# A change to a kernel

A Trainium2 kernel in raw Bass. Each change is traced through the code before it is run; then its result is given, and at the end why.

## The inputs

From the reference program:

~~~python
kernel_name = 'mk_xattn_seq_d4_seqx_r4_14c2b4'
~~~

The reference program's inputs, by name, type and shape:

~~~text
x: float32 [8, 256, 512]
ctx_2048: float32 [8, 256, 512]
mask_BxS2_ik0: int32 [8, 256]
L0_xattn_ln1_w: float32 [512]
L0_xattn_ln1_b: float32 [512]
L0_xattn_ln2_w: float32 [512]
L0_xattn_ln2_b: float32 [512]
L0_xattn_maa_x: float32 [512]
L0_xattn_maa_w1: float32 [512, 160]
L0_xattn_maa_w2: float32 [5, 32, 512]
L0_xattn_maa_stack: float32 [1, 5, 512]
L0_xattn_time_decay: float32 [512]
L0_xattn_td_w1: float32 [512, 64]
L0_xattn_td_w2: float32 [64, 512]
L0_xattn_u: float32 [32, 16, 1]
L0_xattn_Wr: float32 [512, 512]
L0_xattn_Wk: float32 [512, 512]
L0_xattn_Wv: float32 [512, 512]
L0_xattn_Wg: float32 [512, 512]
L0_xattn_Wo: float32 [512, 512]
L0_xattn_gn_w: float32 [512]
L0_xattn_gn_b: float32 [512]
L0_xattn_ffn_maa_k: float32 [512]
L0_xattn_ffn_maa_r: float32 [512]
L0_xattn_Wfk: float32 [512, 512]
L0_xattn_Wfr: float32 [512, 512]
L0_xattn_Wfv: float32 [512, 512]
L1_xattn_q_w: float32 [512, 512]
L1_xattn_q_b: float32 [512]
L1_xattn_kv_w: float32 [512, 1024]
L1_xattn_kv_b: float32 [1024]
L1_xattn_out_w: float32 [512, 512]
L1_xattn_out_b: float32 [512]
L1_xattn_postnorm_w: float32 [512]
L1_xattn_mlp_w1: float32 [512, 2048]
L1_xattn_mlp_b1: float32 [2048]
L1_xattn_mlp_w2: float32 [2048, 512]
L1_xattn_mlp_b2: float32 [512]
L2_xattn_ln1_w: float32 [512]
L2_xattn_ln1_b: float32 [512]
L2_xattn_ln2_w: float32 [512]
L2_xattn_ln2_b: float32 [512]
L2_xattn_maa_x: float32 [512]
L2_xattn_maa_w1: float32 [512, 160]
L2_xattn_maa_w2: float32 [5, 32, 512]
L2_xattn_maa_stack: float32 [5, 512]
L2_xattn_time_decay: float32 [512]
L2_xattn_decay_w1: float32 [512, 64]
L2_xattn_decay_w2: float32 [64, 512]
L2_xattn_faaaa: float32 [32, 16]
L2_xattn_Wr: float32 [512, 512]
L2_xattn_Wk: float32 [512, 512]
L2_xattn_Wv: float32 [512, 512]
L2_xattn_Wg: float32 [512, 512]
L2_xattn_Wo: float32 [512, 512]
L2_xattn_gn_w: float32 [512]
L2_xattn_gn_b: float32 [512]
L2_xattn_ffn_maa_k: float32 [512]
L2_xattn_ffn_maa_r: float32 [512]
L2_xattn_ffn_Wk: float32 [512, 512]
L2_xattn_ffn_Wr: float32 [512, 512]
L2_xattn_ffn_Wv: float32 [512, 512]
L3_xattn_w_q: float32 [512, 512]
L3_xattn_w_k: float32 [512, 512]
L3_xattn_w_v: float32 [512, 512]
L3_xattn_w_o: float32 [512, 512]
L3_xattn_alpha: float32 []
~~~

## The kernel

This version passes the check below. Parts that the changes do not touch are left out, as marked.

~~~python
import numpy as np
from contextlib import ExitStack
import concourse.bass as bass
from concourse import mybir
F32 = mybir.dt.float32
F32R = mybir.dt.float32r
I32 = mybir.dt.int32
ALU = mybir.AluOpType
ACT = mybir.ActivationFunctionType
AX = mybir.AxisListType.X
P = 128
E = 512
NC = E // P
B = 8
T = 256
TT = T // P
S = 16
HT = P // S
DM = 32
DD = 64
NG = 16
EPS = 1e-5
(LN1W, LN1B, MAAX, MAAK, MAAW, MAAV, MAAR, MAAG, DECAY, BONUS,
 GNW, GNB, LN2W, LN2B, FMK, FMR) = range(16)
NPAR = 16
(A_XK, C_OT, A_XW, A_PK, C_GNT, A_XR, C_WO, A_PD1, A_XG, A_PD2, C_XT, A_PR, C_FR, A_XV, C_FK, A_PG,
 C_FV, A_CF, A_PV, F_XT, A_VT, F_W1) = range(22)
NJ = 22
IN_C = (C_OT, C_GNT, C_WO, C_XT, C_FR, C_FK, C_FV)
IN_F = (F_XT, F_W1)
MIXES = {A_XK: (0, 0, F_XT), A_XW: (1, 1, F_W1), A_XR: (3, 2, A_PK), A_XG: (4, 3, A_PD1), A_XV: (2, 4, A_PR)}
SLOTS = [[A_XK, C_OT], [A_XW, A_PK], [C_GNT, A_XR], [C_WO], [A_PD1, A_XG, A_PD2], [C_XT, A_PR], [C_FR],
         [A_XV], [C_FK], [A_PG], [C_FV], [A_CF], [A_PV], [F_XT], [A_VT], [F_W1]]
ON_POOL = (1, 3, 5, 7, 9, 11, 13)
def up_to(n, per, k):
    return n * per + k
def wait(eng, sem, value):
    if not (isinstance(value, int) and value <= 0):
        eng.wait_ge(sem, value)
def wait_apart(eng, s, sem, value):
    eng.wait_ge(sem, value)
    eng.nop().then_inc(s["parted"], 1)
def in_step(t, j):
    return 0 <= (t - 1 if j in IN_C else t + 2 if j in IN_F else t + 1) < B
class Step:
    def __init__(self, layer, t, u=None):
        tt = t if u is None else u * 2 + t
        self.first_t, self.t, self.parity = t, tt, t % 2
        self.wkv, self.behind = 0 <= t < B, in_step(t, C_OT)
        self.ahead, self.first = in_step(t, A_XK), in_step(t, F_XT)
        self.nb, self.nc = tt + B * layer, tt + (B * layer - 1)
        self.na, self.nf = tt + (B * layer + 1), tt + (B * layer + 2)
        self.steps = tt + (2 + (B + 3) * layer)
        made = [sum(in_step(i, j) for i in range(-2, t) for j in range(p, NJ, 2)) + B * layer * NJ // 2
                for p in range(2)]
        self.fills = [m if u is None else u * NJ + m for m in made]
        self.jobs = sum(made) if u is None else u * (2 * NJ) + sum(made)
    def job(self, j):
        return self.jobs + sum(in_step(self.first_t, i) for i in range(j + 1))
    def fills_before(self, j):
        return self.fills[j % 2] + sum(in_step(self.first_t, i) for i in range(j % 2, j, 2))
    def read(self, j):
        return self.fills_before(j) + 1
def pipeline(eng, layer, body):
    for t in (-2, -1, 0):
        body(Step(layer, t))
    with eng.Fori(0, 2) as u:
        body(Step(layer, 1, u))
        body(Step(layer, 2, u))
    for t in (5, 6, 7, 8):
        body(Step(layer, t))
def rwkv_layer(nc, layer, k, sems, w, x_src, x_dst):
    ident, stT, s0, selr, red, head8 = k["ident"], k["stT"], k["s0"], k["selr"], k["red"], k["head8"]
    tag = f"r{layer}_"
    with ExitStack() as ctx:
        def sb(name, shape, dt=F32):
            return ctx.enter_context(nc.sbuf_tensor(tag + name, shape, dt))
# ... lines 78 to 97 left out
        ext = sb("ext", [P, NC, T + 1])
        c0, c1, xr = (sb(n, [P, 1024]) for n in ("c0", "c1", "xr"))
        ext2 = sb("ext2", [P, NC, T + 1])
        th = sb("th", [P, 4, T])
# ... lines 102 to 107 left out
        hsum = small[:, 64:128]
        hvar = small[:, 128:192]
        hve = small[:, 192:256]
        hrs = small[:, 256:320]
        coef = small[:, 320:384]
        nhalf = k["nhalf"]
        def cm(x):
            return x[:, :].rearrange("p (c t) -> p c t", c=NC)
        def tm(x):
            return x[:, :].rearrange("p (s e) -> p s e", s=TT)
        D, V, O = k["D"], k["V"], k["O"]
        dcm = [d[:, :, :].rearrange("p b (c t) -> p (b c) t", t=T) for d in D]
        s = sems
        xs = x_src.rearrange("b (s p) e -> b p s e", p=P)
        xd = x_dst.rearrange("b (s p) e -> b p s e", p=P)
        def step_end(eng, st):
            eng.nop().then_inc(s["step_done"], 1)
            wait_apart(eng, s, s["step_done"], up_to(st.steps, 5, 5))
        def job_of(st, j):
            return D[j % 2], dcm[j % 2]
        with nc.Block() as block:
            @block.sync
            def _(sp):
                for dst, name in ((w1, "w1"), (td1, "td1"), (wk, "Wk"), (wv, "Wv"), (wr, "Wr"), (wg, "Wg"),
                                  (wo, "Wo"), (wfr, "Wfr"), (wfk, "Wfk"), (wfv, "Wfv")):
                    sp.dma_start(dst[:, :, :], w[name].rearrange("(c p) n -> p c n", p=P)).then_inc(s["weights"], 16)
                sp.dma_start(w2[:, :], w["w2"][0:P, :]).then_inc(s["weights"], 16)
                sp.wait_ge(s["zeros"], up_to(layer, 7, 2))
                sp.dma_start(w2g[0:DM, :], w["w2"][P:P + DM, :]).then_inc(s["weights"], 16)
                sp.dma_start(td2[0:DD, :], w["td2"]).then_inc(s["weights"], 16)
                sp.dma_start(par[:, :, :], w["par"]).then_inc(s["weights"], 16)
                sp.wait_ge(s["weights"], up_to(layer, 16 * 14, 16 * 14))
                def body(st):
                    if st.behind:
                        sp.dma_start(tm(xr), xs[st.t - 1]).then_inc(s["x_residual"], 16)
                        wait_apart(sp, s, s["x_new"], up_to(st.nc, 1, 1))
                        sp.dma_start(xd[st.t - 1], tm(xr)).then_inc(s["x_stored"], 16)
                    if st.first:
                        if st.ahead:
                            wait_apart(sp, s, s["dense"], st.job(A_CF))
                        sp.dma_start(tm(a0), xs[st.t + 2]).then_inc(s["x_loaded"], 16)
                        sp.wait_ge(s["x_loaded"], up_to(st.nf, 16, 16))
                    if st.behind:
                        sp.wait_ge(s["x_stored"], up_to(st.nc, 16, 16))
                    step_end(sp, st)
                pipeline(sp, layer, body)
            @block.tensor
            def _(pe):
                pe.wait_ge(s["weights"], up_to(layer, 16 * 14, 16 * 14))
                pe.wait_ge(s["zeros"], up_to(layer, 7, 7))
                def free(st, j):
                    wait(pe, s[f"free{j % 2}"], st.fills_before(j))
                    return job_of(st, j)
                def transposes_cm(dst, src):
                    for c in range(NC):
                        for tt in range(TT):
                            m = pe.transpose(dst[:, c, tt * P:(tt + 1) * P], src[:, tt, c * P:(c + 1) * P], ident[:, :])
                    return m
                def transposes_tm(dst, src):
                    for tt in range(TT):
                        for c in range(NC):
                            m = pe.transpose(dst[:, tt, c * P:(c + 1) * P], src[:, c, tt * P:(tt + 1) * P], ident[:, :])
                    return m
                def product_cm(dst, wt, x):
                    for o in range(NC):
                        for c in range(NC):
                            m = pe.matmul(dst[:, o, :], wt[:, c, o * P:(o + 1) * P], x[:, c, :],
                                          start=(c == 0), stop=(c == NC - 1))
                    return m
                def product_tm(dst, wt, x):
                    for tt in range(TT):
                        for c in range(NC):
                            m = pe.matmul(dst[:, tt, :], x[:, c, tt * P:(tt + 1) * P], wt[:, c, :],
                                          start=(c == 0), stop=(c == NC - 1))
                    return m
                def dense(st, j):
                    dt_, dc = free(st, j)
                    q = st.parity
                    if j == C_OT:
                        m = transposes_tm(dt_, oP)
                    elif j == C_GNT:
                        pe.wait_ge(s["gn_scaled"], up_to(st.nc, 1, 1))
                        m = transposes_cm(dc, tm(c1))
                    elif j == C_WO:
                        pe.wait_ge(s["gated"], up_to(st.nc, 1, 1))
                        m = product_tm(dt_, wo, cm(c0))
                    elif j == C_XT:
                        pe.wait_ge(s["normed2"], up_to(st.nc, 2, 2))
                        m = transposes_cm(dc, tm(c1))
                    elif j == C_FR:
                        pe.wait_ge(s["mix2"], up_to(st.nc, 8, 4))
                        m = product_tm(dt_, wfr, cm(c1))
# ... lines 200 to 205 left out
                    elif j == F_XT:
                        pe.wait_ge(s["normed1"], up_to(st.nf, 2, 2))
                        m = transposes_cm(dc, tm(m0))
                    elif j == F_W1:
                        pe.wait_ge(s["mix0"], up_to(st.nf, 4, 4))
                        for c in range(NC):
                            pe.matmul(dt_[:, 0, 0:T], w1[:, c, 0:P], cm(m0)[:, c, :], start=(c == 0), stop=(c == NC - 1))
# ... lines 213 to 244 left out
                def spread_v(st, g):
                    c, jg = g // 4, g % 4
                    for half in range(2):
                        n = 2 * g + half
                        if n >= 2:
                            pe.wait_ge(s["kv"], up_to(st.nb, 2 * NG, n - 1))
                        for i in range(2):
                            j = 4 * (2 * half + i) + jg
                            for part in (vhi, vlo):
                                m = pe.matmul(V[half][:, i * T:(i + 1) * T], selr[:, j, :], part[st.parity][:, c, :],
                                              start=(part is vhi), stop=(part is vlo))
                        m.then_inc(s["spread"], 1)
                def reduce_heads(st, g):
                    c, jg = g // 4, g % 4
                    if jg == 0 and c >= 2:
                        pe.wait_ge(s["o_read"], up_to(st.nb, NC, c - 1))
                    pe.wait_ge(s["rs"] if g not in ON_POOL else s["rs_pool"],
                               rs_value(st, g))
                    for q in range(4):
                        m = pe.matmul(O[c % 2][32 * q:32 * q + 32, 0:T], red[:, jg, :], state[g % 2][:, q, :],
                                      start=(jg == 0), stop=(jg == 3))
                    m.then_inc(s["reduced"], 1)
                def body(st):
                    if st.wkv:
                        spread_v(st, 0)
                    for g in range(NG):
                        if st.wkv and g >= 1:
                            spread_v(st, g)
                        for j in SLOTS[g]:
                            if in_step(st.first_t, j):
                                dense(st, j)
                        if st.wkv and g >= 1:
                            reduce_heads(st, g - 1)
                    if st.wkv:
                        reduce_heads(st, NG - 1)
                        pe.wait_ge(s["reduced"], up_to(st.nb, NG, NG))
                    pe.wait_ge(s["dense"], st.job(NJ - 1))
                    step_end(pe, st)
                pipeline(pe, layer, body)
            @block.scalar
            def _(act):
                act.wait_ge(s["weights"], up_to(layer, 16 * 14, 16 * 14))
                act.wait_ge(s["zeros"], up_to(layer, 7, 7))
                def dense(st, j):
                    dt_, dc = job_of(st, j)
                    q = st.parity
                    def made():
                        act.wait_ge(s["dense"], st.job(j))
# ... lines 293 to 313 left out
                    elif j == C_FR:
                        made()
                        act.wait_ge(s["mix2"], up_to(st.nc, 8, 8))
                        act.activation(tm(c0), dt_[:, :, :], ACT.Tanh, scale=0.5).then_inc(fr, 1)
                    elif j == C_FK:
                        made()
                        act.activation(cm(c1), dc, ACT.Relu).then_inc(fr, 1)
                        act.wait_ge(fr, st.read(j))
                        act.activation(c1[:, :], c1[:, :], ACT.Square).then_inc(s["kk"], 1)
                    elif j == F_W1:
                        made()
# ... lines 325 to 327 left out
                        act.activation(thg[0:DM, :], dt_[0:DM, 0, T:2 * T], ACT.Tanh).then_inc(s["tanh1"], 1)
                        act.wait_ge(s["tanh1"], up_to(st.nf, 5, 5))
                        act.nop().then_inc(fr, 1)
                    elif j == A_PK:
# ... lines 332 to 358 left out
                def wkv(st, g):
                    c, jg = g // 4, g % 4
                    if jg == 0:
                        if c >= 1:
                            act.wait_ge(s["scanned"], up_to(st.nb, NG, 4 * c))
                        act.activation(wrep[:, :, :], decay[st.parity][:, c:c + 1, 0:T].broadcast_to([P, 4, T]),
                                       ACT.Copy).then_inc(s["wrep"], 1)
                    if g >= 1:
                        act.wait_ge(s["scanned"], up_to(st.nb, NG, g))
                    act.activation(drive[:, :, 0:1],
                                   s0[:, bass.ds(st.t, 1), c, jg:S:4].rearrange("p a j -> p j a"),
                                   ACT.Copy).then_inc(s["s0_in"], 1)
                def read_o(st, c):
                    act.wait_ge(s["reduced"], up_to(st.nb, NG, 4 * c + 4))
                    if st.behind and c == 0:
                        act.wait_ge(s["hvar"], up_to(st.nc, 1, 1))
                    act.activation(oP[:, c, :], O[c % 2][:, 0:T], ACT.Copy).then_inc(s["o_read"], 1)
                def body(st):
                    for g in range(NG):
                        if st.wkv:
                            wkv(st, g)
                            if g % 4 == 1 and g >= 4:
                                read_o(st, g // 4 - 1)
                        for j in SLOTS[g]:
                            if in_step(st.first_t, j):
                                dense(st, j)
                    if st.wkv:
                        read_o(st, NC - 1)
                        act.wait_ge(s["o_read"], up_to(st.nb, NC, NC))
                    if st.first:
                        act.wait_ge(s["tanh1"], up_to(st.nf, 5, 5))
                    if st.ahead:
                        act.wait_ge(s["v_high"], up_to(st.na, 1, 1))
                    if st.behind:
                        act.wait_ge(s["kk"], up_to(st.nc, 1, 1))
                    step_end(act, st)
                pipeline(act, layer, body)
            @block.gpsimd
            def _(pool):
                pool.memset(w2g[:, :], 0.0).then_inc(s["zeros"], 1)
                pool.memset(td2[:, :], 0.0).then_inc(s["zeros"], 1)
                pool.memset(th[:, :, :], 0.0).then_inc(s["zeros"], 1)
                pool.memset(thg[:, :], 0.0).then_inc(s["zeros"], 1)
                pool.memset(td[:, :], 0.0).then_inc(s["zeros"], 1)
                pool.memset(decay[0][:, :, 0:1], 0.0).then_inc(s["zeros"], 1)
                pool.memset(decay[1][:, :, 0:1], 0.0).then_inc(s["zeros"], 1)
                def inverse_root(ssem, var, tmp, out, n, scale):
                    pool.tensor_scalar(tmp, var, scale, EPS, ALU.mult, ALU.add).then_inc(ssem, 1)
                    pool.wait_ge(ssem, up_to(n, 2, 1))
                    pool.tensor_tensor(out, tmp, nhalf[:, 0:tmp.shape[1]], ALU.pow).then_inc(ssem, 1)
                def dense(st, j):
                    q = st.parity
                    if j == C_GNT:
                        wait_apart(pool, s, s["hvar"], up_to(st.nc, 1, 1))
                        inverse_root(s["hrs"], hvar, hve, hrs, st.nc, 1.0 / S)
                        pool.wait_ge(s["hrs"], up_to(st.nc, 2, 2))
                        v = c1[:, :].rearrange("p (h j) -> p h j", j=S)
                        pool.tensor_tensor(v, v, hrs.unsqueeze(2).broadcast_to([P, TT * NC * HT, S]),
                                           ALU.mult).then_inc(s["gn_scaled"], 1)
                    elif j == C_WO:
                        _, mv, vare, rstd = norms["2"]
                        wait_apart(pool, s, s["moments2"], up_to(st.nc, 2, 2))
                        inverse_root(s["rstd2"], mv[:, :, 1], vare, rstd, st.nc, 1.0)
                    elif j in MIXES:
                        turn = MIXES[j][1]
                        pool.wait_ge(s["shift_mixed"], up_to(st.na, 20, 4 * turn + 4))
                        m = cm((m0, m1)[turn % 2])
                        pool.tensor_tensor(m, m, ext[:, :, 1:T + 1], ALU.add).then_inc(s["mixed"], 1)
                    elif j == A_PV:
                        pool.wait_ge(s["v_high"], up_to(st.na, 1, 1))
                        pool.tensor_tensor(vlo[1 - q][:, :, :], cm(m1), vhi[1 - q][:, :, :].bitcast(F32),
                                           ALU.subtract).then_inc(s["v_low"], 1)
                def wkv(st, g):
                    if g in ON_POOL:
                        c = g // 4
                        pool.wait_ge(s["scanned"], up_to(st.nb, NG, g + 1))
                        pool.tensor_tensor(state[g % 2][:, :, :], state[g % 2][:, :, :],
                                           rT[st.parity][:, c:c + 1, :].broadcast_to([P, 4, T]),
                                           ALU.mult).then_inc(s["rs_pool"], 1)
                def body(st):
                    for g in range(NG):
                        if st.wkv:
                            wkv(st, g)
                        if st.first and A_PV in SLOTS[g]:
                            _, mv, vare, rstd = norms["1"]
                            wait_apart(pool, s, s["moments1"], up_to(st.nf, 2, 2))
                            inverse_root(s["rstd1"], mv[:, :, 1], vare, rstd, st.nf, 1.0)
                        for j in SLOTS[g]:
                            if in_step(st.first_t, j):
                                dense(st, j)
                    if st.wkv:
                        pool.wait_ge(s["rs_pool"], up_to(st.nb, len(ON_POOL), len(ON_POOL)))
                    if st.ahead:
                        pool.wait_ge(s["v_low"], up_to(st.na, 1, 1))
                        pool.wait_ge(s["mixed"], up_to(st.na, 5, 5))
                    if st.behind:
                        pool.wait_ge(s["rstd2"], up_to(st.nc, 2, 2))
                    if st.first:
                        pool.wait_ge(s["rstd1"], up_to(st.nf, 2, 2))
                    step_end(pool, st)
                pipeline(pool, layer, body)
            @block.vector
            def _(dve):
                dve.wait_ge(s["weights"], up_to(layer, 16 * 14, 16 * 14))
                def moments(x, n, which):
                    stats, mv, _, rstd = norms[which]
                    for tt in range(TT):
                        dve.bn_stats(stats[:, tt, :], x[:, tt, :]).then_inc(s["stats" + which], 1)
                    for tt in range(TT):
                        wait_apart(dve, s, s["stats" + which], up_to(n, 2, tt + 1))
                        dve.bn_aggr(mv[:, tt, :], stats[:, tt, :]).then_inc(s["moments" + which], 1)
                def normalise(x, out, n, which):
                    stats, mv, _, rstd = norms[which]
                    dve.wait_ge(s["moments" + which], up_to(n, 2, 2))
                    dve.wait_ge(s["rstd" + which], up_to(n, 2, 2))
                    for tt in range(TT):
                        dve.tensor_scalar(out[:, tt, :], x[:, tt, :], mv[:, tt, 0:1], rstd[:, tt:tt + 1],
                                          ALU.subtract, ALU.mult).then_inc(s["normed" + which], 1)
                def shift(src, out, sem):
                    dve.tensor_tensor(cm(out), src[:, :, 0:T], src[:, :, 1:T + 1], ALU.subtract).then_inc(sem, 1)
                def mix(out, shifted, src, coef_row, sem):
                    for c in range(NC):
                        dve.scalar_tensor_tensor(out=cm(out)[:, c, :], in0=cm(shifted)[:, c, :],
                                                 scalar=par[:, coef_row, c:c + 1], in1=src[:, c, 1:T + 1],
                                                 op0=ALU.mult, op1=ALU.add).then_inc(sem, 1)
                def dense(st, j):
                    dt_, dc = job_of(st, j)
                    q = st.parity
                    def made():
                        dve.wait_ge(s["dense"], st.job(j))
                    def read(j):
                        dve.wait_ge(s[f"free{j % 2}"], st.read(j))
                    fr = s[f"free{j % 2}"]
                    if j == C_OT:
                        made()
                        for tt in range(TT):
                            m = dve.tensor_tensor(
                                tm(c0)[:, tt, :].rearrange("p (c h j) -> p c h j", c=NC, h=HT),
                                dt_[:, tt, :].rearrange("p (c j h) -> p c h j", c=NC, h=HT),
                                uv[1 - q][:, tt, :].rearrange("p (c h j) -> p c h j", c=NC, h=HT), ALU.add)
# ... lines 499 to 507 left out
                    elif j == C_GNT:
                        read(j)
                        dve.scalar_tensor_tensor(out=cm(c0), in0=cm(c0), scalar=0.5, in1=gT[1 - q][:, :, :],
                                                 op0=ALU.mult, op1=ALU.mult).then_inc(s["gated"], 1)
                    elif j == C_WO:
                        made()
                        dve.wait_ge(s["x_residual"], up_to(st.nc, 16, 16))
                        dve.tensor_tensor(tm(xr), tm(xr), dt_[:, :, :], ALU.add).then_inc(fr, 1)
                        read(j)
                        moments(tm(xr), st.nc, "2")
# ... lines 518 to 526 left out
                    elif j == C_FV:
                        made()
                        read(C_FR)
                        dve.scalar_tensor_tensor(out=tm(c0), in0=tm(c0), scalar=1.0, in1=dt_[:, :, :],
                                                 op0=ALU.add, op1=ALU.mult).then_inc(fr, 1)
                        read(j)
                        dve.scalar_tensor_tensor(out=xr[:, :], in0=c0[:, :], scalar=0.5, in1=xr[:, :],
                                                 op0=ALU.mult, op1=ALU.add).then_inc(s["x_new"], 1)
                    elif j == F_XT:
                        read(j)
                        shift(ext, sx, s["shifted1"])
                        dve.wait_ge(s["shifted1"], up_to(st.nf, 1, 1))
                        mix(m0, sx, ext, MAAX, s["mix0"])
                    elif j in MIXES:
# ... lines 541 to 544 left out
                        for c in range(NC):
                            m = dve.scalar_tensor_tensor(out=cm((m0, m1)[turn % 2])[:, c, :], in0=dc[:, c, :],
                                                         scalar=par[:, MAAK + f, c:c + 1], in1=cm(sx)[:, c, :],
                                                         op0=ALU.add, op1=ALU.mult).then_inc(s["shift_mixed"], 1)
                        dve.wait_ge(s["shift_mixed"], up_to(st.na, 20, 4 * turn + 4))
                        dve.nop().then_inc(fr, 1)
                    elif j == A_PG:
                        dve.wait_ge(s["g_tanh"], up_to(st.na, 1, 1))
                        dve.scalar_tensor_tensor(out=gT[1 - q][:, :, :], in0=cm(a0), scalar=1.0, in1=dc,
                                                 op0=ALU.add, op1=ALU.mult).then_inc(fr, 1)
                        read(j)
                        read(A_PR)
                        read(A_PK)
                        for c in range(NC):
                            dve.scalar_tensor_tensor(out=cm(a0)[:, c, :], in0=rT[1 - q][:, c, :],
                                                     scalar=par[:, BONUS, c:c + 1], in1=kT[1 - q][:, c, :],
                                                     op0=ALU.mult, op1=ALU.mult).then_inc(s["ruk"], 1)
                    elif j == A_CF:
                        made()
                        dve.tensor_copy(coef, dt_[:, 0, 0:TT * NC * HT]).then_inc(fr, 1)
                    elif j == A_VT:
                        made()
                        read(A_CF)
                        dve.tensor_tensor(uv[1 - q][:, :, :].rearrange("p s (h j) -> p (s h) j", j=S),
                                          dt_[:, :, :].rearrange("p s (h j) -> p (s h) j", j=S),
                                          coef.unsqueeze(2).broadcast_to([P, TT * NC * HT, S]), ALU.mult).then_inc(fr, 1)
                def wkv(st, g):
                    c = g // 4
                    k_ = kT[st.parity][:, c:c + 1, 0:T - 1].broadcast_to([P, 2, T - 1])
                    if g >= 1:
                        dve.wait_ge(s["scanned"], up_to(st.nb, NG, g))
                    for half in range(2):
                        dve.wait_ge(s["spread"], up_to(st.nb, 2 * NG, 2 * g + half + 1))
                        dve.tensor_tensor(drive[:, 2 * half:2 * half + 2, 1:T],
                                          V[half][:, :].rearrange("p (i t) -> p i t", i=2)[:, :, 0:T - 1], k_,
                                          ALU.mult).then_inc(s["kv"], 1)
                    dve.wait_ge(s["kv"], up_to(st.nb, 2 * NG, 2 * g + 2))
                    dve.wait_ge(s["s0_in"], up_to(st.nb, NG, g + 1))
                    dve.wait_ge(s["wrep"], up_to(st.nb, NC, c + 1))
                    if g >= 2:
                        dve.wait_ge(s["reduced"], up_to(st.nb, NG, g - 1))
                    dve.tensor_tensor_scan(state[g % 2][:, :, :].rearrange("p j t -> p (j t)"),
                                           wrep[:, :, :].rearrange("p j t -> p (j t)"),
                                           drive[:, :, :].rearrange("p j t -> p (j t)"),
                                           0.0, ALU.mult, ALU.add).then_inc(s["scanned"], 1)
                    if g not in ON_POOL:
                        dve.wait_ge(s["scanned"], up_to(st.nb, NG, g + 1))
                        dve.tensor_tensor(state[g % 2][:, :, :], state[g % 2][:, :, :],
                                          rT[st.parity][:, c:c + 1, :].broadcast_to([P, 4, T]),
                                          ALU.mult).then_inc(s["rs"], 1)
                def body(st):
                    for g in range(NG):
                        if st.wkv:
                            wkv(st, g)
                        if st.behind and g == 1:
                            dve.wait_ge(s["squared"], up_to(st.nc, 1, 1))
                            dve.tensor_reduce(hvar, oP[:, :, :].rearrange("p c (h j) -> p (c h) j", j=S), AX, ALU.add)\
                               .then_inc(s["hvar"], 1)
                        if st.first and A_PV in SLOTS[g]:
                            dve.wait_ge(s["x_loaded"], up_to(st.nf, 16, 16))
                            moments(tm(a0), st.nf, "1")
                        if st.first and F_XT in SLOTS[g]:
                            if st.ahead:
                                dve.wait_ge(s["dense"], st.job(A_PV))
                            normalise(tm(a0), tm(m0), st.nf, "1")
                        for j in SLOTS[g]:
                            if in_step(st.first_t, j):
                                dense(st, j)
                    if st.wkv:
                        dve.wait_ge(s["rs"], rs_value(st, NG - 1))
                    if st.ahead:
                        dve.wait_ge(s[f"free{A_VT % 2}"], st.read(A_VT))
                    if st.first:
                        dve.wait_ge(s["mix0"], up_to(st.nf, 4, 4))
                    if st.behind:
                        dve.wait_ge(s["x_new"], up_to(st.nc, 1, 1))
                    step_end(dve, st)
                pipeline(dve, layer, body)
def rs_value(st, g):
    if g in ON_POOL:
        return up_to(st.nb, len(ON_POOL), ON_POOL.index(g) + 1)
    mine = [i for i in range(NG) if i not in ON_POOL]
    return up_to(st.nb, len(mine), mine.index(g) + 1)
NH = 16
DH = 32
KEYS = 2 * T
KT = KEYS // P
F = 2048
NF = F // P
RMS_EPS = 1e-6
MASKED = -3e38
QB, KB, VB, PW, B1 = 0, NC, 2 * NC, 3 * NC, 4 * NC
L_CT, L_XT, L_Q, L_K, L_V, L_P, L_RT, L_RB, L_OUT, L_NT, L_H, L_M2 = 0, 1, 2, 3, 5, 7, 23, 24, 25, 26, 27, 31
NJ_L = 32
def latent_layer(nc, k, s, w, ctx_dram, mask, x_src, x_dst):
    ident, nhalf = k["ident"], k["nhalf"]
    with ExitStack() as ctx:
        def sb(name, shape, dt=F32):
            return ctx.enter_context(nc.sbuf_tensor("l_" + name, shape, dt))
# ... lines 644 to 669 left out
        D, V, O = k["D"], k["V"], k["O"]
# ... lines 671 to 680 left out
        xd = x_dst.rearrange("b (s p) e -> b p s e", p=P)
        def made_value(n, j):
            return up_to(n, NJ_L, j + 1)
        def fills_before(n, j):
            return up_to(n, NJ_L // 2, j // 2)
        def batch_end(eng, n):
            eng.nop().then_inc(s["l_batch_done"], 1)
            wait_apart(eng, s, s["l_batch_done"], up_to(n, 5, 5))
        with nc.Block() as block:
            @block.sync
            def _(sp):
# ... lines 692 to 697 left out
                with sp.Fori(0, B) as n:
# ... lines 699 to 701 left out
                    wait_apart(sp, s, s["l_new"], up_to(n, 1, 1))
                    sp.dma_start(xd[n], xtok[:, :, :]).then_inc(s["l_stored"], 16)
                    sp.wait_ge(s["l_stored"], up_to(n, 16, 16))
                    batch_end(sp, n)
# ... lines 706 to 710 left out
                    def free(j):
                        if j >= 2:
                            pe.wait_ge(s[f"l_free{j % 2}"], fills_before(n, j))
                        return D[j % 2], dcm[j % 2]
                    def evacuated(j):
                        pe.wait_ge(s[f"l_free{j % 2}"], fills_before(n, j) + 1)
                    def done(m):
                        m.then_inc(s["l_dense"], 1)
                    def transposes_cm(dst, src):
                        for c in range(NC):
                            for tt in range(TT):
                                m = pe.transpose(dst[:, c, tt * P:(tt + 1) * P], src[:, tt, c * P:(c + 1) * P],
                                                 ident[:, :])
                        return m
                    def product_tm(dst, wt, x, n_in):
                        for tt in range(TT):
                            for c in range(n_in):
                                m = pe.matmul(dst[:, tt, :], x[:, c, tt * P:(tt + 1) * P], wt[:, c, :],
                                              start=(c == 0), stop=(c == n_in - 1))
                        return m
# ... lines 731 to 759 left out
                    def scores(h):
                        c, hh = h // 4, h % 4
                        if h == 0:
                            evacuated(L_Q)
                            evacuated(L_K)
                            evacuated(L_K + 1)
                        for tt in range(TT):
                            if h >= 1:
                                pe.wait_ge(s["l_masked"], up_to(n, TT * NH, TT * (h - 1) + tt + 1))
                            pe.matmul(V[tt][:, :], qz[:, c, hh, tt * P:(tt + 1) * P], kT[:, c, :],
                                      start=True, stop=True).then_inc(s["l_scores"], 1)
                    def turn(h):
                        pe.wait_ge(s["l_exp"], up_to(n, TT * NH, TT * (h + 1)))
                        _, dc = free(L_P + h)
                        for kt in range(KT):
                            for tt in range(TT):
                                m = pe.transpose(dc[:, kt, tt * P:(tt + 1) * P],
                                                 probs[h % 2][tt][:, kt * P:(kt + 1) * P], ident[:, :])
                        done(m)
# ... lines 779 to 836 left out
                    def made(j):
                        act.wait_ge(s["l_dense"], made_value(n, j))
                        return D[j % 2], dcm[j % 2]
                    def done(m, j):
                        m.then_inc(s[f"l_free{j % 2}"], 1)
# ... lines 842 to 854 left out
                    def exps(h):
                        act.wait_ge(s["l_neg"], up_to(n, NH, h + 1))
                        for tt in range(TT):
                            p_ = probs[h % 2][tt]
                            act.activation(p_[:, :], p_[:, :], ACT.Exp, bias=neg[:, TT * h + tt:TT * h + tt + 1],
                                           scale=1.0 / DH, accum_out=total[:, tt * NH + h:tt * NH + h + 1])\
                               .then_inc(s["l_exp"], 1)
                    def evacuate(h):
                        _, dc = made(L_P + h)
                        if h >= 8:
                            act.wait_ge(s["l_values"], up_to(n, NC, h // 4 - 1))
                        done(act.activation(ring[:, h % 8, :, :], dc, ACT.Copy), L_P + h)
                    def read_o(c):
                        act.wait_ge(s["l_values"], up_to(n, NC, c + 1))
                        act.activation(aT[:, c, :], O[c % 2][:, 0:T], ACT.Copy).then_inc(s["l_o_read"], 1)
# ... lines 870 to 903 left out
            def _(pool):
# ... lines 905 to 907 left out
                with pool.Fori(0, B) as n:
# ... lines 909 to 914 left out
                    wait_apart(pool, s, s["l_squares"], up_to(n, 2, 2))
                    pool.tensor_scalar(meane, squares, 1.0 / E, RMS_EPS, ALU.mult, ALU.add).then_inc(s["l_rstd"], 1)
                    pool.wait_ge(s["l_rstd"], up_to(n, 2, 1))
                    pool.tensor_tensor(rstd, meane, nhalf[:, 0:2], ALU.pow).then_inc(s["l_rstd"], 1)
# ... lines 919 to 921 left out
            def _(dve):
                dve.wait_ge(s["l_weights"], 16 * 10)
                dve.wait_ge(s["l_zeros"], 2)
                def batch(n):
                    def made(j):
                        dve.wait_ge(s["l_dense"], made_value(n, j))
                        return D[j % 2], dcm[j % 2]
                    def done(m, j):
                        m.then_inc(s[f"l_free{j % 2}"], 1)
# ... lines 931 to 940 left out
                    def mask_and_max(h):
                        if h >= 2:
                            dve.wait_ge(s["l_dense"], made_value(n, L_P + h - 2))
                        for tt in range(TT):
                            wait_apart(dve, s, s["l_scores"], up_to(n, TT * NH, TT * h + tt + 1))
                            dve.tensor_tensor_reduce(probs[h % 2][tt][:, :], V[tt][:, :], maskb[:, :], 1.0, MASKED,
                                                     ALU.add, ALU.max, top[:, TT * h + tt:TT * h + tt + 1])\
                               .then_inc(s["l_masked"], 1)
                        dve.wait_ge(s["l_masked"], up_to(n, TT * NH, TT * h + TT))
                        dve.tensor_scalar(neg[:, TT * h:TT * h + TT], top[:, TT * h:TT * h + TT], -1.0 / DH, None,
                                          ALU.mult).then_inc(s["l_neg"], 1)
                    def evacuate(h):
                        _, dc = made(L_P + h)
                        if h >= 8:
                            dve.wait_ge(s["l_values"], up_to(n, NC, h // 4 - 1))
                        done(dve.tensor_copy(ring[:, h % 8, :, :], dc), L_P + h)
# ... lines 957 to 985 left out
X_CT, X_XT, X_K, X_V, X_S, X_PT, X_O = range(7)
def cross_layer(nc, k, s, w, ctx_dram, x_src, out):
    ident = k["ident"]
    scale = float(E) ** -0.5
    with ExitStack() as ctx:
        def sb(name, shape, dt=F32):
            return ctx.enter_context(nc.sbuf_tensor("x_" + name, shape, dt))
# ... lines 993 to 1007 left out
        D = k["D"]
# ... lines 1009 to 1012 left out
        def made_value(n, j):
            return up_to(n, 7, j + 1 + 4)
        def fills_before(n, j):
            return up_to(n, 4 - j % 2, j // 2 + 2)
        def batch_end(eng, n):
            eng.nop().then_inc(s["x_batch_done"], 1)
            wait_apart(eng, s, s["x_batch_done"], up_to(n, 4, 4))
        with nc.Block() as block:
            @block.sync
            def _(sp):
                for dst, name in ((wq, "wq"), (wk, "wk"), (wv, "wv"), (wo, "wo")):
                    sp.dma_start(dst[:, :, :], w[name].rearrange("(c p) n -> p c n", p=P)).then_inc(s["x_weights"], 16)
                sp.dma_start(alpha[:, :], w["alpha"].partition_broadcast(P)).then_inc(s["x_weights"], 16)
                with sp.Fori(0, B) as n:
                    sp.dma_start(ctok[:, :, :], cs[n]).then_inc(s["x_ctx"], 16)
                    sp.dma_start(xtok[:, :, :], xs[n]).then_inc(s["x_x"], 16)
                    wait_apart(sp, s, s["x_y"], up_to(n, 2, 2))
                    sp.dma_start(yd[n], y[:, :, :]).then_inc(s["x_out"], 16)
                    sp.wait_ge(s["x_out"], up_to(n, 16, 16))
                    batch_end(sp, n)
# ... lines 1033 to 1048 left out
                    def free(j):
                        pe.wait_ge(s[f"x_free{j % 2}"], fills_before(n, j))
                        return D[j % 2], dcm[j % 2]
                    def evacuated(j):
                        pe.wait_ge(s[f"x_free{j % 2}"], fills_before(n, j) + 1)
                    def done(m):
                        m.then_inc(s["x_dense"], 1)
# ... lines 1056 to 1108 left out
                    def made(j):
                        act.wait_ge(s["x_dense"], made_value(n, j))
                        return D[j % 2], dcm[j % 2]
                    def done(m, j):
                        m.then_inc(s[f"x_free{j % 2}"], 1)
# ... lines 1114 to 1132 left out
            def _(dve):
                dve.wait_ge(s["x_weights"], 16 * 5)
                def batch(n):
                    def made(j):
                        dve.wait_ge(s["x_dense"], made_value(n, j))
                        return D[j % 2], dcm[j % 2]
# ... lines 1139 to 1142 left out
                    dve.wait_ge(s["x_top"], up_to(n, 1, 1))
                    dve.tensor_scalar(neg, top, -scale, None, ALU.mult).then_inc(s["x_neg"], 1)
                    dve.wait_ge(s["x_free0"], fills_before(n, X_S) + 1)
                    dve.reciprocal(inv, total).then_inc(s["x_inv"], 1)
                    dve.wait_ge(s["x_inv"], up_to(n, 1, 1))
                    dve.tensor_scalar(gain, inv, alpha[:, 0:1], None, ALU.mult).then_inc(s["x_gain"], 1)
                    dve.wait_ge(s["x_gain"], up_to(n, 1, 1))
                    dve.wait_ge(s["x_x"], up_to(n, 16, 16))
# ... lines 1151 to 1160 left out
RWKV_SEMS = """weights zeros step_done dense free0 free1 spread kv s0_in wrep scanned rs rs_pool reduced o_read
# ... lines 1162 to 1164 left out
LATENT_SEMS = """l_batch_done l_weights l_zeros l_ctx l_x l_mask l_bias l_dense l_free0 l_free1 l_scores l_masked
l_neg l_exp l_values l_o_read l_inv l_scaled l_attended l_residual l_squares l_biased l_rstd l_normed l_new
l_stored""".split()
CROSS_SEMS = """x_batch_done x_weights x_ctx x_x x_dense x_free0 x_free1 x_top x_neg x_inv x_gain x_y x_out""".split()
def four_layers(nc, t, out):
    scratch = [nc.dram_tensor(f"x_after_{i}", [B, T, E], F32, kind="Internal").ap() for i in range(3)]
    with ExitStack() as ctx:
        def sb(name, shape, dt=F32):
            return ctx.enter_context(nc.sbuf_tensor(name, shape, dt))
        s = {n: ctx.enter_context(nc.semaphore("s_" + n)) for n in ["constants", "rounded", "parted"] + RWKV_SEMS + LATENT_SEMS + CROSS_SEMS}
        k = dict(
# ... lines 1176 to 1178 left out
            D=[ctx.enter_context(nc.psum_tensor(f"D{i}", [P, 2, 512], F32)) for i in range(2)],
            V=[ctx.enter_context(nc.psum_tensor(f"V{i}", [P, 512], F32)) for i in range(2)],
            O=[ctx.enter_context(nc.psum_tensor(f"O{i}", [P, 512], F32)) for i in range(2)],
        )
        with nc.sbuf_tensor("sel", [P, S, P], F32) as sel, nc.Block() as block:
            @block.sync
            def _(sp):
                for dst, name in ((k["ident"], "c_ident"), (sel, "c_sel"), (k["red"], "c_red"), (k["head8"], "c_head8"),
                                  (k["stT"], "state_rows"), (k["s0"], "state_heads")):
                    sp.dma_start(dst[tuple([slice(None)] * len(dst.shape))], t[name]).then_inc(s["constants"], 16)
                sp.wait_ge(s["constants"], 16 * 6)
            @block.vector
            def _(dve):
                dve.memset(k["nhalf"][:, :], -0.5).then_inc(s["rounded"], 1)
                dve.wait_ge(s["constants"], 16 * 6)
                dve.tensor_copy(k["selr"][:, :, :], sel[:, :, :]).then_inc(s["rounded"], 1)
                dve.wait_ge(s["rounded"], 2)
        def rw(i):
            return {n: t[f"r{i}_{n}"] for n in ("w1", "w2", "td1", "td2", "Wk", "Wv", "Wr", "Wg", "Wo", "Wfr", "Wfk", "Wfv", "par")}
# ... lines 1198 to 1242 left out
def kernel(**inputs):
    import concourse.bacc as bacc
    from concourse.bass_utils import run_bass_kernel_spmd
    nc = bacc.Bacc("TRN2", target_bir_lowering=False, num_devices=1)
    arrays = {f"in_{n}": x for n, x in laid_out(inputs).items()}
    t = {n[3:]: nc.dram_tensor(n, x.shape, mybir.dt.from_np(x.dtype), kind="ExternalInput").ap()
         for n, x in arrays.items()}
    out = nc.dram_tensor("out", [B, T, E], F32, kind="ExternalOutput").ap()
    four_layers(nc, t, out)
    r = run_bass_kernel_spmd(nc, [arrays], core_ids=[0])
    return r.results[0]["out"]
~~~

## The check

Each version is built for the chip and then run in the instruction-level simulator with its race detector on. The run must end, and the outputs must be finite and agree with the reference within bounds. A version can fail by a data race, a semaphore race, a deadlock, NaN or inf, wrong values, a read of memory that it has not written, or a refusal by the build. The simulator fills memory that was never written with NaN and refuses most reads of bytes that still belong to an earlier tile. The race detector takes semaphore waits and drains, with what follows from them, as order. Queue order serves between TensorE's matmuls and transposes, except in the row-tile case below; on another engine it does not order a compute instruction's write after an earlier compute instruction's read, whatever the distance. It also counts as data races, when nothing orders them, two engines on one PSUM bank and 32-partition quadrant, reads included; two matmuls from different row tiles of one tiling mode into one bank and quadrant; and two Pool instructions in which different Q7 cores both read or both write the same 16 partitions, the cores being counted from each operand's start partition. A wait on an engine's compute instruction covers its earlier compute instructions. Most reads of SBUF or PSUM bytes last written under another tensor's name are refused, padding included.

## Change 1, to the kernel above

~~~diff
--- before.py
+++ after.py
@@ -23,14 +23,14 @@
 (LN1W, LN1B, MAAX, MAAK, MAAW, MAAV, MAAR, MAAG, DECAY, BONUS,
  GNW, GNB, LN2W, LN2B, FMK, FMR) = range(16)
 NPAR = 16
-(A_XK, C_OT, A_XW, A_PK, C_GNT, A_XR, C_WO, A_PD1, A_XG, A_PD2, C_XT, A_PR, C_FR, A_XV, C_FK, A_PG,
- C_FV, A_CF, A_PV, F_XT, A_VT, F_W1) = range(22)
+(A_XK, C_OT, A_XW, A_PK, A_XR, A_PD1, C_GNT, A_XG, A_PD2, A_PR, C_WO, A_XV, C_XT, A_PG, C_FR, A_CF,
+ C_FK, A_PV, F_XT, C_FV, A_VT, F_W1) = range(22)
 NJ = 22
 IN_C = (C_OT, C_GNT, C_WO, C_XT, C_FR, C_FK, C_FV)
 IN_F = (F_XT, F_W1)
 MIXES = {A_XK: (0, 0, F_XT), A_XW: (1, 1, F_W1), A_XR: (3, 2, A_PK), A_XG: (4, 3, A_PD1), A_XV: (2, 4, A_PR)}
-SLOTS = [[A_XK, C_OT], [A_XW, A_PK], [C_GNT, A_XR], [C_WO], [A_PD1, A_XG, A_PD2], [C_XT, A_PR], [C_FR],
-         [A_XV], [C_FK], [A_PG], [C_FV], [A_CF], [A_PV], [F_XT], [A_VT], [F_W1]]
+SLOTS = [[A_XK, C_OT], [A_XW, A_PK], [A_XR, A_PD1], [C_GNT, A_XG, A_PD2], [A_PR], [C_WO], [A_XV], [C_XT, A_PG],
+         [C_FR], [A_CF], [C_FK], [A_PV], [F_XT], [C_FV], [A_VT], [F_W1]]
 ON_POOL = (1, 3, 5, 7, 9, 11, 13)
 def up_to(n, per, k):
     return n * per + k
@@ -408,14 +408,7 @@
                     pool.tensor_tensor(out, tmp, nhalf[:, 0:tmp.shape[1]], ALU.pow).then_inc(ssem, 1)
                 def dense(st, j):
                     q = st.parity
-                    if j == C_GNT:
-                        wait_apart(pool, s, s["hvar"], up_to(st.nc, 1, 1))
-                        inverse_root(s["hrs"], hvar, hve, hrs, st.nc, 1.0 / S)
-                        pool.wait_ge(s["hrs"], up_to(st.nc, 2, 2))
-                        v = c1[:, :].rearrange("p (h j) -> p h j", j=S)
-                        pool.tensor_tensor(v, v, hrs.unsqueeze(2).broadcast_to([P, TT * NC * HT, S]),
-                                           ALU.mult).then_inc(s["gn_scaled"], 1)
-                    elif j == C_WO:
+                    if j == C_WO:
                         _, mv, vare, rstd = norms["2"]
                         wait_apart(pool, s, s["moments2"], up_to(st.nc, 2, 2))
                         inverse_root(s["rstd2"], mv[:, :, 1], vare, rstd, st.nc, 1.0)
@@ -428,6 +421,13 @@
                         pool.wait_ge(s["v_high"], up_to(st.na, 1, 1))
                         pool.tensor_tensor(vlo[1 - q][:, :, :], cm(m1), vhi[1 - q][:, :, :].bitcast(F32),
                                            ALU.subtract).then_inc(s["v_low"], 1)
+                def scale_heads(st):
+                    wait_apart(pool, s, s["hvar"], up_to(st.nc, 1, 1))
+                    inverse_root(s["hrs"], hvar, hve, hrs, st.nc, 1.0 / S)
+                    pool.wait_ge(s["hrs"], up_to(st.nc, 2, 2))
+                    v = c1[:, :].rearrange("p (h j) -> p h j", j=S)
+                    pool.tensor_tensor(v, v, hrs.unsqueeze(2).broadcast_to([P, TT * NC * HT, S]),
+                                       ALU.mult).then_inc(s["gn_scaled"], 1)
                 def wkv(st, g):
                     if g in ON_POOL:
                         c = g // 4
@@ -439,13 +439,15 @@
                     for g in range(NG):
                         if st.wkv:
                             wkv(st, g)
-                        if st.first and A_PV in SLOTS[g]:
+                        if st.first and C_FK in SLOTS[g]:
                             _, mv, vare, rstd = norms["1"]
                             wait_apart(pool, s, s["moments1"], up_to(st.nf, 2, 2))
                             inverse_root(s["rstd1"], mv[:, :, 1], vare, rstd, st.nf, 1.0)
                         for j in SLOTS[g]:
                             if in_step(st.first_t, j):
                                 dense(st, j)
+                        if st.behind and g == 1:
+                            scale_heads(st)
                     if st.wkv:
                         pool.wait_ge(s["rs_pool"], up_to(st.nb, len(ON_POOL), len(ON_POOL)))
                     if st.ahead:
@@ -600,7 +602,7 @@
                             dve.wait_ge(s["squared"], up_to(st.nc, 1, 1))
                             dve.tensor_reduce(hvar, oP[:, :, :].rearrange("p c (h j) -> p (c h) j", j=S), AX, ALU.add)\
                                .then_inc(s["hvar"], 1)
-                        if st.first and A_PV in SLOTS[g]:
+                        if st.first and C_FK in SLOTS[g]:
                             dve.wait_ge(s["x_loaded"], up_to(st.nf, 16, 16))
                             moments(tm(a0), st.nf, "1")
                         if st.first and F_XT in SLOTS[g]:
~~~

### Trace

1. The hunks, in order.
 - Job numbers: A_XR=4, A_PD1=5, C_GNT=6, A_XG=7, A_PD2=8, A_PR=9, C_WO=10, A_XV=11, C_XT=12, A_PG=13, C_FR=14, A_CF=15, C_FK=16, A_PV=17, F_XT=18, C_FV=19. The numbers of A_XK, C_OT, A_XW, A_PK, A_VT and F_W1 stay. The bank D[j % 2] and the semaphore free0/free1 follow the number.
 - SLOTS: the same 22 jobs over 16 slots. C_GNT is in slot 3, C_WO in 5, C_XT in 7, C_FR in 8, A_CF in 9, C_FK in 10, A_PV in 11, F_XT in 12, C_FV in 13.
 - Pool `dense`: the C_GNT branch is removed.
 - Pool `scale_heads`: the same body (hvar, hve, hrs, c1, semaphores hrs, gn_scaled).
 - Pool `body`: the rstd1 block moves to the slot of C_FK, and `scale_heads` runs after the jobs of g == 1.
 - Vector `body`: the x_loaded wait and `moments(tm(a0), ..., "1")` move to the slot of C_FK.

2. Does SLOTS, flattened, still follow job order, as `st.job(j)` needs? The list reads 0,1 | 2,3 | 4,5 | 6,7,8 | 9 | 10 | 11 | 12,13 | 14 | 15 | 16 | 17 | 18 | 19 | 20 | 21. It does. Each parity still holds 11 jobs, so `B * layer * NJ // 2` = 88 per layer and `u * NJ` = 22 per two full steps still count both parities. The free counts close with `wait(pe, s[f"free{j % 2}"], st.fills_before(j))`.

3. Are the m0/m1 turns still safe by job order? A_XR refills m0 and names A_PK (3 < 4). A_XG refills m1 and names A_PD1 (5 < 7). A_XV refills m0 and names A_PR (9 < 11). F_XT normalises into m0 after `dve.wait_ge(s["dense"], st.job(A_PV))`, and 17 < 18. The lines in MIXES that wait on that third field are left out, but the order they would need exists.

4. Does `scale_heads` at g == 1 find its input? Vector issues, in g == 1 and before its jobs, the reduce that raises hvar; it waits for squared, raised in the left-out part of C_OT (slot 0). Pool in g == 1 first does `wkv(st, 1)`, then the A_XW mix, which waits for shift_mixed from Vector's slot 1, and then `wait_apart(pool, s, s["hvar"], up_to(st.nc, 1, 1))`. Vector's slot 1 needs nothing from `scale_heads`. The tensor engine waits for gn_scaled only in slot 3. The three operations wait on hrs at 1 and 2 of each pair as before, so neither a cycle nor an unwaited read appears here. The reuse of oP is held by `act.wait_ge(s["hvar"], up_to(st.nc, 1, 1))` in `read_o`.

5. Is a0 free when x is loaded into it? Vector writes the r·u·k product into a0 in A_PG (slot 7), and the tensor engine uses it for A_CF (slot 9). Sync waits `s["dense"], st.job(A_CF)` before the load. Slot 9 precedes slot 10, so as far as A_CF goes, the load can finish before Vector's slot 10. The memory hazard is closed.

6. What else must Sync pass before that load? Its body is printed whole. In order: `sp.dma_start(tm(xr), xs[st.t - 1])`, `wait_apart(sp, s, s["x_new"], up_to(st.nc, 1, 1))`, `sp.dma_start(xd[st.t - 1], tm(xr))`, and only then, under `if st.first`, the dense wait and `sp.dma_start(tm(a0), xs[st.t + 2])`. So in a step that is both behind and first, the load comes after the wait for x_new of the same step.
 x_new has its increment in Vector's C_FV job: `op0=ALU.mult, op1=ALU.add).then_inc(s["x_new"], 1)`. C_FV is now in slot 13. Before the change it was in slot 10, while the x_loaded wait was in slot 12.

7. Trips by hand for layer 0.
 - t = -2: in_step for C_ jobs is 0 <= -3, false; for F_ jobs 0 <= 0 < 8, true. ahead is false (-1). Sync loads at once and x_loaded reaches 16. nf = 0, so Vector waits for 16. It passes.
 - t = -1: ahead is true (0), behind false. Sync waits for A_CF, done by the tensor engine in slot 9, then loads; x_loaded is 32. Vector in slot 10 waits for nf = 1, value 32. It passes.
 - t = 0: first, ahead and wkv hold, and behind is 0 <= -1, false. x_loaded is 48 and Vector waits for 48. It passes.
 - t = 1 (u = 0, first trip of the Fori): behind is 0 <= 0, true; first is 0 <= 3 < 8, true. nc = 0 and nf = 3. Sync waits for x_new >= 1 with x_new at 0. Vector walks slots 0 to 9, and in slot 10 meets `dve.wait_ge(s["x_loaded"], up_to(st.nf, 16, 16))`, that is 64, with x_loaded at 48.

8. Could another party break the cycle of step 7? x_loaded rises only through Sync's load into a0, which stands behind x_new on Sync's own stream. x_new rises only in Vector's C_FV, three slots after the wait on Vector's own stream. Vector's stream holds `for g in range(NG)` with the wait at g == 10 and C_FV at g == 13, and no instruction there can pass the wait. The last trips (t = 6 and later) have first false and would pass, but they are never reached. The moved block is not even the only way in: the slot of A_PV, now 11, also precedes 13.

9. How do the other engines end? Pool in slot 10 waits for moments1 of nf = 3, which Vector never issues. The tensor engine runs a little further, to spread_v(11), whose wait `s["kv"]` needs Vector's products. ScalarE stops on scanned. All five streams are blocked, and no `step_done` for this step can complete.

10. Could a fault be met before slot 10 of step 1? In steps -2 to 0 only A_ and F_ jobs run, in the relative order A_XK, A_XW, A_PK, A_XR, A_PD1, A_XG, A_PD2, A_PR, A_XV, A_PG, A_CF, A_PV, which is unchanged. F_XT still precedes A_VT. In step 1 the C_ jobs C_OT, C_GNT, C_WO, C_XT and C_FR keep their order too and use c0, c1 and xr, which A_ jobs do not touch in the printed lines. C_GNT, C_WO, C_XT and C_FR keep even numbers. A_CF moves ahead of C_FK, and its result goes to coef, read by A_VT after `read(A_CF)`. Parts of these branches are left out, so a race there cannot be excluded, but none shows. No operand shape, dtype or tensor size changes, so the build has nothing new to refuse, and the semaphore wait of a Fori step is a run-time value.

11. Weighing. The cycle between Vector's wait for x_loaded (64) and Sync's wait for x_new (1) in step t = 1 of layer 0 is certain on every schedule, because each side's increment lies later on the other side's in-order stream. An unseen race in a left-out branch is only possible. The forecast is that the run stops there for ever.

Verdict before the run: it deadlocks (chance of passing: 2 in 100).

### Result

The version deadlocked.

~~~text
DeadlockException: Deadlock detected!
simulate(): machine quiescent with 16 timeline(s) still parked — deadlock:
  Core 0: DVE waits for SP, SP waits for DVE.
  The program has branches, so an instruction said to be still to come may never run.
  Core 0: DVE is stuck at I-5700 (BNStats, kernel.py:468): s_x_loaded (Sem121) is 48 and must be >= 64. SP I-145 (DMACopy, kernel.py:148) would add 16, but comes 5 instructions after I-131, where SP is stuck; 8 more instructions would add to it.
  Core 0: SP is stuck at I-131 (EventSemaphore, just before kernel.py:144): s_x_new (Sem119) is 0 and must be >= 1. DVE I-5792 (TensorScalarPtr, kernel.py:535) would add 1, but co
~~~

## Trying a fix

Steps 6 and 7 found it: DVE at I-5700 needs s_x_loaded 64 against 48; SP at I-131 needs s_x_new 1 against 0. The message is cut after naming TensorScalarPtr. Sync must load before waiting for x_new; this keeps the new job order.

~~~diff
--- before.py
+++ after.py
@@ -141,6 +141,4 @@
                     if st.behind:
                         sp.dma_start(tm(xr), xs[st.t - 1]).then_inc(s["x_residual"], 16)
-                        wait_apart(sp, s, s["x_new"], up_to(st.nc, 1, 1))
-                        sp.dma_start(xd[st.t - 1], tm(xr)).then_inc(s["x_stored"], 16)
                     if st.first:
                         if st.ahead:
@@ -149,4 +147,6 @@
                         sp.wait_ge(s["x_loaded"], up_to(st.nf, 16, 16))
                     if st.behind:
+                        wait_apart(sp, s, s["x_new"], up_to(st.nc, 1, 1))
+                        sp.dma_start(xd[st.t - 1], tm(xr)).then_inc(s["x_stored"], 16)
                         sp.wait_ge(s["x_stored"], up_to(st.nc, 16, 16))
                     step_end(sp, st)
~~~

Sync now needs only A_CF from slot 9 before the load that slot 10 awaits, and C_FV can then raise x_new for the store. The dense wait still guards a0, while xr is stored only after x_new; all counts stay. The load may now overlap C_FK, whose printed lines do not touch a0. Left-out branches and the changed bank parities could hide a second fault, but the printed waits make a pass likely. Chance of passing: 85 in 100.

The patched version passed the check.

The run confirms the cause and that moving the `x_new` wait and the store cures the cycle; the patched version was not run on a chip. The store of `xr` can no longer overlap the `a0` load, because `sp.wait_ge(s["x_loaded"], up_to(st.nf, 16, 16))` now precedes it. The "must" in "Sync must load before waiting for x_new" is too strong: going back to the job order before the change, with C_FV ahead of Vector's wait for the load, is another cure, at the cost of the change.

## Why change 1 failed

The deciding rule comes from the code and the message: each increment lies behind the other engine's blocked wait, so no schedule reaches either. Before the change C_FV was in slot 10 and Vector's wait for the load in slot 12, so the result that Sync stores came first. A chip would hang too; the Trainium skill's page "Debugging Trainium Hangs" lists unsatisfiable semaphore waits as a cause.

The trace in hindsight. The forecast was right, by the real cause. Steps 6 and 7 decided it.

Step 9 is false in "to spread_v(11), whose wait `s["kv"]` needs Vector's products". For g = 11 the waits ask for 21 and 22 within the step, and Vector's `wkv(st, 10)`, issued before the x_loaded wait, has already brought kv to 22. The first kv wait that cannot be met is in spread_v(12), which asks for 23. The deadlock is unaffected.

Steps 3, 5 and 10 rest partly on left-out branches. The deadlock alone settled step 10's doubt only in that no other fault was reported first. The patched version, with the same slots, passed the check, so no second fault stood behind the first there.

To carry over. When jobs are moved between slots so that one engine's wait for a load comes before the job whose result another queue stores, check whether the issuing queue waits for that result ahead of the load, in the first step where both conditions hold.
